# Ordering the Pool engine's pacing memsets with their own semaphore in the attention and mixture-of-experts kernel

A Trainium2 kernel in raw Bass, reviewed for correctness before it was run.

## The reference

~~~python
import numpy as np
import jax
import jax.numpy as jnp
def _softmax(x, axis=-1):
    return jax.nn.softmax(x, axis=axis)
def _gelu(x):
    return jax.nn.gelu(x, approximate=True)
def _silu(x):
    return jax.nn.silu(x)
def _sigmoid(x):
    return jax.nn.sigmoid(x)
def _layernorm(x, axis=-1, eps=1e-05):
    m = jnp.mean(x, axis=axis, keepdims=True)
    v = jnp.var(x, axis=axis, keepdims=True)
    return (x - m) / jnp.sqrt(v + eps)
def _scatter_add(tgt, idx, src, axis=0):
    return tgt.at[idx].add(src)
def _segment_sum(src, seg, n):
    return jax.ops.segment_sum(src, seg, n)
kernel_name = 'mk_xattn_ffn_d1_seqx_r8_1b0d84'
def setup_inputs(seed: int=0):
    np.random.seed(seed)
    _w = jnp.asarray
    def _rec_inputs():
        import jax
        import jax.numpy as jnp
        _rk = jax.random.key(seed)
        x = -0.0005207 + 1.001 * jax.random.normal(jax.random.fold_in(_rk, 1), (64, 64, 256), jnp.float32)
        _lenS = 64 - jax.random.randint(jax.random.fold_in(_rk, 7), (64,), 0, max(1, 64 // 4) + 1, jnp.int32)
        _lenS2 = 64 - jax.random.randint(jax.random.fold_in(_rk, 8), (64,), 0, max(1, 64 // 4) + 1, jnp.int32)
        _ctx_2048P = jax.random.normal(jax.random.fold_in(_rk, 12), (64, 16, 256), jnp.float32)
        _ctx_2048c = jax.random.dirichlet(jax.random.fold_in(_rk, 512), 0.3 * jnp.ones((16,), jnp.float32), (64, 64))
        _ctx_2048t = jnp.einsum('bsk,bkd->bsd', _ctx_2048c, _ctx_2048P)
        _ctx_2048t = _ctx_2048t * jax.lax.rsqrt(jnp.mean(jnp.square(_ctx_2048t)) + 1e-12) * 0.953939
        ctx_2048 = -5.72187e-05 + 0.999849 * (_ctx_2048t + 0.3 * jax.random.normal(jax.random.fold_in(_rk, 612), (64, 64, 256), jnp.float32))
        _validS = jnp.arange(64)[None, :] < _lenS[:, None]
        _validS2 = jnp.arange(64)[None, :] < _lenS2[:, None]
        _causal = jnp.tril(jnp.ones((64, 64), dtype=bool))
        mask_BxSx4224_bf0 = jnp.logical_not(jnp.ones((64, 64, 528), dtype=bool))
        return (x, ctx_2048, mask_BxSx4224_bf0)
    x, ctx_2048, mask_BxSx4224_bf0 = _rec_inputs()
    def _L0_xattn_setup():
        import jax, jax.numpy as jnp
        import numpy as np
        import math
        DIM = 256
        B, Q_LEN, KV_LEN = (8, 128, 512)
        key = jax.random.key(seed)
        ks = jax.random.split(key, 8)
        x = jax.random.normal(ks[0], (B, Q_LEN, DIM), dtype=jnp.float32)
        mask = jnp.zeros((B, Q_LEN, KV_LEN + Q_LEN), dtype=bool)
        k_cache = jax.random.normal(ks[1], (B, KV_LEN, DIM), dtype=jnp.float32)
        v_cache = jax.random.normal(ks[2], (B, KV_LEN, DIM), dtype=jnp.float32)
        scale = 1.0 / math.sqrt(DIM)
        wq = jax.random.normal(ks[3], (DIM, DIM), dtype=jnp.float32) * scale
        wk = jax.random.normal(ks[4], (DIM, DIM), dtype=jnp.float32) * scale
        wv = jax.random.normal(ks[5], (DIM, DIM), dtype=jnp.float32) * scale
        wo = jax.random.normal(ks[6], (DIM, DIM), dtype=jnp.float32) * scale
        return {'x': x, 'mask': mask, 'k_cache': k_cache, 'v_cache': v_cache, 'wq': wq, 'wk': wk, 'wv': wv, 'wo': wo}
    _L0_xattn_all = _L0_xattn_setup()
    _L0_xattn_in = {k: v for k, v in _L0_xattn_all.items() if k in ('wq', 'wk', 'wv', 'wo')}
    del _L0_xattn_all
    def _L0_ffn_setup():
        import jax, jax.numpy as jnp
        import numpy as np
        B, S, H = (1, 128, 256)
        E, F, FS = (32, 96, 512)
        TOP_K = 4
        SCALE = 0.02
        key = jax.random.key(seed)
        ks = jax.random.split(key, 9)
        return {'hidden_states': jax.random.normal(ks[0], (B, S, H), jnp.float32), 'router_weight': jax.random.normal(ks[1], (E, H), jnp.float32) * SCALE, 'w_gate': jax.random.normal(ks[2], (E, H, F), jnp.float32) * SCALE, 'w_up': jax.random.normal(ks[3], (E, H, F), jnp.float32) * SCALE, 'w_down': jax.random.normal(ks[4], (E, F, H), jnp.float32) * SCALE, 'sw_gate': jax.random.normal(ks[5], (H, FS), jnp.float32) * SCALE, 'sw_up': jax.random.normal(ks[6], (H, FS), jnp.float32) * SCALE, 'sw_down': jax.random.normal(ks[7], (FS, H), jnp.float32) * SCALE, 'sgate_w': jax.random.normal(ks[8], (H, 1), jnp.float32) * SCALE}
    _L0_ffn_all = _L0_ffn_setup()
    _L0_ffn_in = {k: v for k, v in _L0_ffn_all.items() if k in ('router_weight', 'w_gate', 'w_up', 'w_down', 'sw_gate', 'sw_up', 'sw_down', 'sgate_w')}
    del _L0_ffn_all
    return {'x': x, 'ctx_2048': ctx_2048, 'mask_BxSx4224_bf0': mask_BxSx4224_bf0, 'L0_xattn_wq': _L0_xattn_in['wq'], 'L0_xattn_wk': _L0_xattn_in['wk'], 'L0_xattn_wv': _L0_xattn_in['wv'], 'L0_xattn_wo': _L0_xattn_in['wo'], 'L0_ffn_router_weight': _L0_ffn_in['router_weight'], 'L0_ffn_w_gate': _L0_ffn_in['w_gate'], 'L0_ffn_w_up': _L0_ffn_in['w_up'], 'L0_ffn_w_down': _L0_ffn_in['w_down'], 'L0_ffn_sw_gate': _L0_ffn_in['sw_gate'], 'L0_ffn_sw_up': _L0_ffn_in['sw_up'], 'L0_ffn_sw_down': _L0_ffn_in['sw_down'], 'L0_ffn_sgate_w': _L0_ffn_in['sgate_w']}
def reference(x, ctx_2048, mask_BxSx4224_bf0, L0_xattn_wq, L0_xattn_wk, L0_xattn_wv, L0_xattn_wo, L0_ffn_router_weight, L0_ffn_w_gate, L0_ffn_w_up, L0_ffn_w_down, L0_ffn_sw_gate, L0_ffn_sw_up, L0_ffn_sw_down, L0_ffn_sgate_w):
    import jax
    import jax.numpy as jnp
    def _L0_xattn_ref(x, mask, k_cache, v_cache, wq, wk, wv, wo):
        import jax, jax.numpy as jnp
        import numpy as np
        import math
        DIM = 256
        B, Q_LEN, KV_LEN = (8, 128, 512)
        q = jnp.einsum('bsd,ed->bse', x, wq)
        k_new = jnp.einsum('bsd,ed->bse', x, wk)
        v_new = jnp.einsum('bsd,ed->bse', x, wv)
        k = jnp.concatenate([k_cache, k_new], axis=1)
        v = jnp.concatenate([v_cache, v_new], axis=1)
        scale = 1.0 / math.sqrt(q.shape[-1])
        scores = jnp.einsum('bqd,bkd->bqk', q, k) * scale
        attn = jax.nn.softmax(scores, axis=-1)
        out = jnp.einsum('bqk,bkd->bqd', attn, v)
        return jnp.einsum('bqd,ed->bqe', out, wo)
    def _L0_ffn_ref(hidden_states, router_weight, w_gate, w_up, w_down, sw_gate, sw_up, sw_down, sgate_w):
        import jax, jax.numpy as jnp
        import numpy as np
        B, S, H = (1, 128, 256)
        E, F, FS = (32, 96, 512)
        TOP_K = 4
        SCALE = 0.02
        b, s, h = hidden_states.shape
        x = hidden_states.reshape(-1, h)
        T = x.shape[0]
        logits = x @ router_weight.T
        probs = jax.nn.softmax(logits.astype(jnp.float32), axis=-1)
        topv, topi = jax.lax.top_k(probs, TOP_K)
        topv = topv / jnp.sum(topv, axis=-1, keepdims=True)
        topv = topv.astype(probs.dtype)
        combine = jnp.zeros((T, E), probs.dtype).at[jnp.arange(T)[:, None], topi].add(topv)
        g = jnp.einsum('th,ehf->etf', x, w_gate)
        u = jnp.einsum('th,ehf->etf', x, w_up)
        act = jax.nn.silu(g) * u
        out = jnp.einsum('te,etf,efh->th', combine, act, w_down)
        shared = jax.nn.silu(x @ sw_gate) * (x @ sw_up) @ sw_down
        out = out + jax.nn.sigmoid(x @ sgate_w) * shared
        return out.reshape(b, s, h)
    x = x + _L0_xattn_ref(_layernorm(x, axis=-1), mask_BxSx4224_bf0, ctx_2048, ctx_2048, L0_xattn_wq, L0_xattn_wk, L0_xattn_wv, L0_xattn_wo)
    x = x + _L0_ffn_ref(_layernorm(x, axis=-1), L0_ffn_router_weight, L0_ffn_w_gate, L0_ffn_w_up, L0_ffn_w_down, L0_ffn_sw_gate, L0_ffn_sw_up, L0_ffn_sw_down, L0_ffn_sgate_w)
    return x
_drawn_inputs = setup_inputs
def setup_inputs(seed=0):
    import zlib
    import numpy as np
    out = dict(_drawn_inputs(seed))
    spreads = {}
    factors = {'L0_ffn_router_weight': 8.0,
     'L0_ffn_w_gate': 8.0,
     'L0_ffn_w_up': 8.0,
     'L0_ffn_w_down': 8.0,
     'L0_ffn_sw_gate': 4.911,
     'L0_ffn_sw_up': 4.829,
     'L0_ffn_sw_down': 4.861,
     'L0_ffn_sgate_w': 8.0}
    for name, (base, spread) in spreads.items():
        noise = np.random.default_rng([zlib.crc32(name.encode()), seed]).standard_normal(out[name].shape)
        drawn = base * np.exp(spread * noise) if base else spread * noise
        out[name] = jnp.asarray(drawn.astype(out[name].dtype))
    for name, factor in factors.items():
        out[name] = (out[name] * factor).astype(out[name].dtype)
    return out
~~~

## The kernel before

This version failed with a data race:

~~~text
RaceCondition: Single-core race (core 0)
WRITE(pause) without proper synchronization with prior op WRITE(pause) which is Pool instruction #119, but this WRITE is only synchronized with Pool instructions through #116.
Prior Instruction I-1884 :  PL Memset out=[dt.float32@pause_set:[[64, 128], [1, 64]]] mode=Const constant=0 
Current Instruction I-1885 :  PL Memset out=[dt.float32@pause_set:[[64, 128], [1, 64]]] mode=Const constant=0 
~~~

Parts that the change does not touch are left out, as marked.

~~~python
from contextlib import ExitStack
import numpy as np
import concourse.bass as bass
from concourse import mybir
ALU = mybir.AluOpType
ACT = mybir.ActivationFunctionType
AXIS = mybir.AxisListType
F32 = mybir.dt.float32
F32R = mybir.dt.float32r
BF16 = mybir.dt.bfloat16
F16 = mybir.dt.float16
I32 = mybir.dt.int32
U32 = mybir.dt.uint32
P = 128
D = 256
DC = D // P
SEQ = 64
EXPERTS = 32
TOP = 4
F = 96
FS = 512
EPS = 1e-5
SCALE = 1.0 / 16.0
ROW = D + 2 * TOP
RING = 6
BLOCK_SCATTERS = 2 * TOP
def build_xattn_moe(nc, x, ctx, ctx_t, wq_t, wk_t, wv_t, wo_t, router_t, w_gate_up, w_down,
                    sw_gate_up, sw_down, sent, returned, out):
    tokens = x.shape[0]
    tiles = tokens // P
    blocks = tiles // 2
    slot_tiles = tokens * TOP // P + EXPERTS
    pairs = slot_tiles // 2
    groups = tokens // 512
    GT = 4
    FB = FS // P
    EARLY = 3
    WITHIN = 9
    SENT_A_STEP = 7
    SENT_WITHIN = 12
    DOWNS = 4
    YR = 4
    assert blocks >= RING and pairs % 4 == 0 and tokens * TOP == tiles * P * TOP
    x_v = x.rearrange("(t p) d -> p t d", p=P)
    ctx_v = ctx.rearrange("(t p) d -> p t d", p=P)
    ctx_t_v = ctx_t.rearrange("(c p) t -> p c t", p=P)
    out_v = out.rearrange("(t p) d -> p t d", p=P)
    sent_head = sent.rearrange("(e r) w -> r e w", r=tokens)[0:P]
    returned_v = returned[P * slot_tiles:P * slot_tiles + tokens * TOP].rearrange("(t p k) d -> p t k d", p=P, k=TOP)
    with ExitStack() as stack:
        def sb(name, shape, dt=F32):
            return stack.enter_context(nc.sbuf_tensor(name, shape, dt))
        def sem(name):
            return stack.enter_context(nc.semaphore(name))
        def under(*parts):
            with ExitStack() as passing:
                return [passing.enter_context(nc.sbuf_tensor(name, [P, words], dt))
                        for name, words, dt in parts]
        def by_chunk(which, n=0):
            return which[:, n * DC * D:(n + 1) * DC * D].rearrange("p (c e) -> p c e", c=DC)
        def by_tile(which, n=0):
            return which[:, n * 2 * D:(n + 1) * 2 * D].rearrange("p (j d) -> p j d", j=2)
        resid = sb("resid", [P, tiles, D])
        hnt = sb("hnt", [P, DC, tokens])
        w_gu = sb("w_gu", [P, DC, EXPERTS, 2 * F])
        ws_gu = sb("ws_gu", [P, DC, 2 * FS])
        ws_d = sb("ws_d", [P, FB, D])
        wr = sb("wr", [P, DC, EXPERTS + 1])
        ident = sb("ident", [P, P])
        plain, split = under(("att_plain", 12 * 512, F32), ("att_split", 4 * 512, F32R))
        arena = sb("arena", [P, 8192])
        w_dn = arena[0:F, 0:EXPERTS * D].rearrange("f (e d) -> f e d", e=EXPERTS)
        picked = [arena[:, 2048 * n:2048 * n + 2048].rearrange("p (t k d) -> p t k d", t=2, k=TOP)
                  for n in range(YR)]
        xn = by_tile(plain, 0)
        ctx_sb = [by_tile(plain, 1 + n) for n in range(2)]
        ctxt_sb = [by_chunk(plain, 3 + n) for n in range(2)]
        qt, kt = by_chunk(plain, 5), by_chunk(plain, 6)
        v_sb = [by_tile(plain, 7 + n) for n in range(2)]
        probs = plain[:, 9 * 512:10 * 512].rearrange("p (j s k) -> p j s k", j=2, s=2)
        probst = plain[:, 10 * 512:11 * 512].rearrange("p (j s q) -> p j s q", j=2, s=2)
        xnt_hi, xnt_lo, ot_hi, ot_lo = (by_chunk(split, n) for n in range(4))
        (w_plain,) = under(("w_plain", 4 * 512, F32))
        act_t = sb("act_t", [P, FB, 512])
        w_att = [by_chunk(w_plain, n) for n in range(4)]
        w_hi_all, w_lo_all = under(("w_hi_all", 4 * 512, F32R), ("w_lo_all", 4 * 512, F32R))
        arena2 = sb("arena2", [P, 4096])
        w_hi = [by_chunk(w_hi_all, n) for n in range(4)]
        w_lo = [by_chunk(w_lo_all, n) for n in range(4)]
        gt = [arena2[:, 512 * n:512 * n + 512].rearrange("p (s c q) -> p s c q", s=2, c=DC)
              for n in range(2)]
        down_e = [arena2[:, 1024 + 512 * n:1536 + 512 * n].rearrange("p (s d) -> p s d", s=2)
                  for n in range(DOWNS)]
        gate_e = arena2[:, 3072:3264].rearrange("p (s f) -> p s f", s=2)
        act_e = arena2[:, 3264:3456].rearrange("p (s f) -> p s f", s=2)
        act_et = arena2[0:F, 3456:3712].rearrange("p (s q) -> p s q", s=2)
        tile_owner = arena2[:, 3712:3712 + slot_tiles]
        tile_at = arena2[0:EXPERTS, 1024:1024 + slot_tiles]
        tile_here = arena2[0:EXPERTS, 1024 + slot_tiles:1024 + 2 * slot_tiles]
        tile_from = arena2[0:EXPERTS, 1536:1536 + slot_tiles]
        tile_new = arena2[0:EXPERTS, 1536 + slot_tiles:1536 + 2 * slot_tiles]
        tile_named = arena2[:, 2048:2048 + slot_tiles]
        rows = sb("rows", [P, RING, 2, ROW])
        no_row = rows[:, RING - 1, 0, :]
        stats = sb("stats", [P, 2, 6])
        moments = sb("moments", [P, 2, 2])
        rstd = sb("rstd", [P, 2])
        h_stats = sb("h_stats", [P, 2, 6])
        h_moments = sb("h_moments", [P, 2, 2])
        h_rstd = sb("h_rstd", [P, 2])
        var_eps = sb("var_eps", [P, 2])
        h_var_eps = sb("h_var_eps", [P, 2])
        neg_half = sb("neg_half", [P, 2])
        first_exp = sb("first_exp", [P, 1])
        negmax = sb("negmax", [P, 2])
        rowsum = sb("rowsum", [P, 2])
        rinv = sb("rinv", [P, 2])
        logits = sb("logits", [P, tiles, EXPERTS + 1])
        shared_gate = sb("shared_gate", [P, tiles])
        gate_den = sb("gate_den", [P, tiles])
        top_val = sb("top_val", [P, tiles, 8])
        top_idx = [sb(f"top_idx{n}", [P, 2, 8], U32) for n in range(2)]
        pause = sb("pause", [P, 64])
        top_diff = sb("top_diff", [P, tiles, TOP])
        top_sum = sb("top_sum", [P, tiles])
        combine = sb("combine", [P, tiles, TOP])
        iota_e = sb("iota_e", [P, EXPERTS])
        place_no = sb("place_no", [P, tiles, TOP])
        before = sb("before", [P, P], F16)
        ones_h = sb("ones_h", [P, P], F16)
        onehot = sb("onehot", [P, 2, TOP, EXPERTS], F16)
        chosen = [sb(f"chosen{n}", [P, 2, EXPERTS], F16) for n in range(2)]
        taken = [sb(f"taken{n}", [P, 2, EXPERTS], F16) for n in range(2)]
        slot_prod = sb("slot_prod", [P, 2, TOP, EXPERTS])
        slot = sb("slot", [P, tiles, TOP], I32)
        upto = sb("upto", [EXPERTS, EXPERTS])
        ones_e = sb("ones_e", [EXPERTS, P])
        region = sb("region", [EXPERTS, 1])
        lane = sb("lane", [EXPERTS, 1])
        lanes_after = sb("lanes_after", [P, 1])
        slot_no = sb("slot_no", [P, slot_tiles])
        count_ci = sb("count_ci", [EXPERTS, 1], I32)
        padded_ci = sb("padded_ci", [EXPERTS, 1], I32)
        padded_c = sb("padded_c", [EXPERTS, 1])
        last_c = sb("last_c", [EXPERTS, 1])
        ends_c = sb("ends_c", [EXPERTS, 1])
        starts_c = sb("starts_c", [EXPERTS, 1])
        shift_c = sb("shift_c", [EXPERTS, 1])
        tile_row = sb("tile_row", [P, slot_tiles], I32)
        tile_expert = sb("tile_expert", [P, slot_tiles], I32)
        meant = sb("meant", [P, 4, TOP])
        meant_no = sb("meant_no", [P, 4, TOP])
        back_to = sb("back_to", [P, 4])
        back = sb("back", [P, slot_tiles], I32)
        psum = [stack.enter_context(nc.psum_tensor(f"bank{i}", [P, 512], F32)) for i in range(8)]
        b_t, b_q, b_k, b_v, b_s, b_p, b_o, b_y = psum
        logit_view = b_p[:, 0:2 * (EXPERTS + 1)].rearrange("p (j e) -> p j e", j=2)
        pos_view = b_q[:, 0:2 * EXPERTS].rearrange("p (j e) -> p j e", j=2)
        count_view = b_p[0:EXPERTS, 400:401]
        ends_view = b_p[0:EXPERTS, 404:405]
        from_view, new_view = b_p[:, 0:slot_tiles], b_p[:, slot_tiles:2 * slot_tiles]
        gt_banks = (b_t, b_p)
        gu_view = b_q[:, 0:4 * F].rearrange("p (s f) -> p s f", s=2)
        gate_banks, up_banks, sum_banks = (b_q, b_s), (b_k, b_v), (b_y, b_o)
        S = {n: sem(n) for n in (
            "consts", "dve_consts", "no_rows", "shared_w", "expert_w", "down_w",
            "x_stats", "x_moments", "x_var", "x_rstd", "xn_ready", "xnt_psum", "xnt_ready", "xnt_lo_ready",
            "w_hi_ready", "w_lo_ready",
            "q_psum", "qt_ready", "k_psum", "kt_ready", "v_psum", "v_ready",
            "scores_psum", "negmax_ready", "probs_ready", "probst_psum", "probst_ready",
            "o_psum", "ot_ready", "ot_lo_ready", "y_psum", "rinv_ready", "attended",
            "h_stats_s", "h_moments_s", "h_var_s", "h_rstd_s", "hn_ready", "hnt_psum", "hnt_ready",
            "logits_psum", "logits_ready", "named_ready", "early_gate", "top_val_ready", "top_idx_ready",
            "onehot_ready", "chosen_ready", "taken_ready", "pos_psum", "pos_read", "slot_ready",
            "count_psum", "ends_psum", "table_psum", "route_dve", "route_act", "tables_ready",
            "gt_psum", "gt_ready", "gu_psum", "gate_e_ready", "act_e_ready",
            "act_et_psum", "act_et_ready", "down_psum", "down_ready",
            "meant_ready", "meant_no_ready", "back_to_ready", "back_ready",
            "sg_psum", "su_psum", "silu_ready", "shared_act", "shared_psum", "shared_added",
            "pick_step", "out_done")}
        w_in = [sem(f"{w}_in") for w in ("wq", "wk", "wv", "wo", "router")]
        x_in = [sem(f"x_in{u}") for u in range(2)]
        ctx_in = [sem(f"ctx_in{u}") for u in range(2)]
        ctxt_in = [sem(f"ctxt_in{u}") for u in range(2)]
        rows_sent = [sem(f"rows_sent{u}") for u in range(RING)]
        tile_in = [sem(f"tile_in{u}") for u in range(RING)]
        down_sent = [sem(f"down_sent{u}") for u in range(DOWNS)]
        picked_in = [sem(f"picked_in{u}") for u in range(YR)]
        POOL_CONSTS = 17
        DVE_CONSTS = 2
        MARK = {"diffs": 1, "padded": 5, "from": 14, "gate_den": 18}
        LAST = EARLY - 1
        def wait(eng, name, count):
            if count > 0:
                eng.wait_ge(S[name], count)
        def there(b):
            return 0 <= b < blocks
        def tile_of(t):
            return resid[:, t, :]
        def weighed_by(g, f):
            if g < EARLY:
                return 0
            due = (FB * (g - EARLY) + f + 1) * (tiles // 2) // (FB * (groups - EARLY) - 1)
            return min(due, tiles // 2)
        block = stack.enter_context(nc.Block())
        @block.sync
        def _(sp):
            def load_x(b):
                u, n = b % 2, b // 2
                if n > 0:
                    sp.wait_ge(x_in[u], 16 * n)
                sp.dma_start(resid[:, 2 * b:2 * b + 2, :], x_v[:, 2 * b:2 * b + 2, :]) \
                    .then_inc(x_in[u], 16)
            def load_ctx_t(b):
                wait(sp, "scores_psum", b - 1)
                sp.dma_start(ctxt_sb[b % 2], ctx_t_v[:, :, 256 * b:256 * b + 256]) \
                    .then_inc(ctxt_in[b % 2], 16)
            def load_ctx(b):
                wait(sp, "o_psum", b - 1)
                sp.dma_start(ctx_sb[b % 2], ctx_v[:, 2 * b:2 * b + 2, :]).then_inc(ctx_in[b % 2], 16)
            load_x(0)
            for n in range(-2, blocks):
                if there(n + 3):
                    load_x(n + 3)
                if there(n + 2):
                    load_ctx_t(n + 2)
                if there(n + 1):
                    load_ctx(n + 1)
                if n == 0:
                    sp.wait_ge(S["consts"], POOL_CONSTS)
                    sp.dma_start(sent_head, no_row.unsqueeze(1).broadcast_to([P, EXPERTS, ROW])) \
                        .then_inc(S["no_rows"], 16)
                if n in (8, 9):
                    c = n - 8
                    sp.dma_start(ws_gu[:, c, :], sw_gate_up[:, c, :]).then_inc(S["shared_w"], 16)
                if n == 10:
                    sp.dma_start(ws_d[:, :, :], sw_down).then_inc(S["shared_w"], 16)
                if n >= 0:
                    e = EXPERTS // blocks
                    sp.dma_start(w_gu[:, :, e * n:e * n + e, :], w_gate_up[:, :, e * n:e * n + e, :]) \
                        .then_inc(S["expert_w"], 16)
            sp.wait_ge(S["y_psum"], blocks)
            sp.dma_start(w_dn, w_down).then_inc(S["down_w"], 16)
            sp.wait_ge(S["tables_ready"], 1)
            for u in range(RING):
                sp.wait_ge(rows_sent[u], 16 * BLOCK_SCATTERS * len(range(u, blocks, RING)))
            for pair in range(pairs):
                u = pair % RING
                _, at = nc.values_load_multi_w_load_instructions(
                    tile_row[0:1, 2 * pair:2 * pair + 2], engines=[mybir.EngineType.SP],
                    min_val=0, max_val=EXPERTS * tokens - P,
                    skip_runtime_bounds_check_because="a tile's first row is a row of an expert's "
                                                      "region, at most its count less a tile on")
                wait(sp, "gt_psum", pair - RING + 1)
                wait(sp, "back_ready", (pair - RING) // 2 + 1)
                for s in range(2):
                    sp.dma_start(rows[:, u, s, :], sent[bass.ds(at[s], P), :]) \
                        .then_inc(tile_in[u], 16)
            sp.wait_ge(S["down_psum"], pairs)
            for u in range(DOWNS):
                sp.wait_ge(down_sent[u], 32 * (pairs // DOWNS))
            for i in range(tiles // 2):
                wait(sp, "pick_step", 2 * TOP * (i - YR + 1))
                sp.dma_start(picked[i % YR], returned_v[:, 2 * i:2 * i + 2, :, :]) \
                    .then_inc(picked_in[i % YR], 16)
            sp.wait_ge(S["pick_step"], TOP * tiles)
            for t in range(tiles - GT, tiles):
                sp.wait_ge(S["shared_added"], t + 1)
                sp.dma_start(out_v[:, t, :], tile_of(t)).then_inc(S["out_done"], 16)
            sp.wait_ge(S["out_done"], 16 * (groups - 1 + GT))
        @block.gpsimd
        def _(pool):
            c = S["consts"]
            pool.memset(ident[:, :], 0.0).then_inc(c, 1)
            pool.memset(before[:, :], 1.0).then_inc(c, 1)
            pool.memset(upto[:, :], 1.0).then_inc(c, 1)
            pool.memset(no_row, 0.0).then_inc(c, 1)
            pool.wait_ge(c, 4)
            pool.affine_select(out=ident[:, :], in_=ident[:, :], compare_op=ALU.not_equal, fill=1.0,
                               base=0, pattern=[[-1, P]], channel_multiplier=1).then_inc(c, 1)
            pool.affine_select(out=before[:, :], in_=before[:, :], compare_op=ALU.is_ge, fill=0.0,
                               base=-1, pattern=[[1, P]], channel_multiplier=-1).then_inc(c, 1)
            pool.affine_select(out=upto[:, :], in_=upto[:, :], compare_op=ALU.is_ge, fill=0.0,
                               base=0, pattern=[[1, EXPERTS]], channel_multiplier=-1).then_inc(c, 1)
            pool.iota(iota_e[:, :], [[1, EXPERTS]], base=0, channel_multiplier=0,
                      allow_small_or_imprecise_dtypes=True).then_inc(c, 1)
            pool.iota(place_no[:, :, :], [[P * TOP, tiles], [1, TOP]], base=P * slot_tiles, channel_multiplier=TOP,
                      allow_small_or_imprecise_dtypes=True).then_inc(c, 1)
            pool.iota(taken[0][:, 0, :], [[tokens // P, EXPERTS]], base=0, channel_multiplier=0,
                      allow_small_or_imprecise_dtypes=True).then_inc(c, 1)
            pool.memset(ones_h[:, :], 1.0).then_inc(c, 1)
            pool.iota(slot_no[:, :], [[P, slot_tiles]], base=0, channel_multiplier=1,
                      allow_small_or_imprecise_dtypes=True).then_inc(c, 1)
            pool.iota(region[:, :], [[0, 1]], base=0, channel_multiplier=tokens,
                      allow_small_or_imprecise_dtypes=True).then_inc(c, 1)
            pool.iota(lane[:, :], [[0, 1]], base=0, channel_multiplier=1,
                      allow_small_or_imprecise_dtypes=True).then_inc(c, 1)
            pool.iota(lanes_after[:, :], [[0, 1]], base=P - 1, channel_multiplier=-1,
                      allow_small_or_imprecise_dtypes=True).then_inc(c, 1)
            pool.memset(ones_e[:, :], 1.0).then_inc(c, 1)
            pool.memset(neg_half[:, :], -0.5).then_inc(c, 1)
            pool.wait_ge(c, POOL_CONSTS)
            def inverse_root(b, mo, mo_sem, var, var_sem, rs, rs_sem):
                wait(pool, mo_sem, b + 1)
                pool.tensor_scalar(var[:, :], mo[:, :, 1], EPS, None, ALU.add).then_inc(S[var_sem], 1)
                wait(pool, var_sem, b + 1)
                pool.tensor_tensor(rs[:, :], var[:, :], neg_half[:, :], ALU.pow) \
                    .then_inc(S[rs_sem], 1)
            def name(b):
                wait(pool, "top_idx_ready", b + 1)
                pool.tensor_scalar(rows[:, b % RING, :, D:D + TOP],
                                   top_idx[b % 2][:, :, 0:TOP].bitcast(I32), 1.0, None, ALU.add) \
                    .then_inc(S["named_ready"], 1)
            def number(b):
                wait(pool, "hn_ready", b + 1)
                pool.tensor_copy(rows[:, b % RING, :, D + TOP:ROW], place_no[:, 2 * b:2 * b + 2, :]) \
                    .then_inc(S["named_ready"], 1)
            sends = [(b, j, k) for b in range(blocks) for j in range(2) for k in range(TOP)]
            sent_now = [0]
            def send():
                b, j, k = sends[sent_now[0]]
                sent_now[0] += 1
                u = b % RING
                if b == 0:
                    pool.wait_ge(S["no_rows"], 16)
                wait(pool, "named_ready", 2 * b + 2)
                wait(pool, "slot_ready", b + 1)
                pool.indirect_dma_start(
                    out=sent,
                    out_offset=bass.IndirectOffsetOnAxis(ap=slot[:, 2 * b + j, k:k + 1], axis=0),
                    in_=rows[:, u, j, :], in_offset=None).then_inc(rows_sent[u], 16)
            def breathe(times=2):
                for _ in range(times):
                    pool.memset(pause[:, :], 0.0)
            def may_send(n):
                return sent_now[0] < len(sends) and sends[sent_now[0]][0] <= n - 4
            for n in range(-2, blocks + 4):
                if n == WITHIN:
                    for _ in range(SENT_WITHIN):
                        send()
                        breathe()
                for turn in range(SENT_A_STEP):
                    if may_send(n):
                        send()
                        if turn in (0, 5):
                            breathe(1)
                    if turn == 1 and there(n - 3):
                        number(n - 3)
                    if turn == 2 and there(n + 2):
                        inverse_root(n + 2, moments, "x_moments", var_eps, "x_var", rstd, "x_rstd")
                    if turn == 4 and there(n - 3):
                        name(n - 3)
                if there(n - 1):
                    inverse_root(n - 1, h_moments, "h_moments_s", h_var_eps, "h_var_s", h_rstd,
                                 "h_rstd_s")
            while sent_now[0] < len(sends):
                send()
                breathe()
            for pair in range(pairs):
                u = pair % DOWNS
                wait(pool, "back_ready", pair // 2 + 1)
                wait(pool, "down_ready", pair + 1)
                for s in range(2):
                    t = 2 * pair + s
                    pool.indirect_dma_start(
                        out=returned,
                        out_offset=bass.IndirectOffsetOnAxis(ap=back[:, t:t + 1], axis=0),
                        in_=down_e[u][:, s, :], in_offset=None).then_inc(down_sent[u], 16)
        @block.scalar
        def _(act):
            for w, src, there_sem in zip((*w_att, wr[:, :, :]), (wq_t, wk_t, wv_t, wo_t, router_t), w_in):
                act.dma_start(w, src.rearrange("(c p) e -> p c e", p=P)).then_inc(there_sem, 16)
            act.wait_ge(S["dve_consts"], DVE_CONSTS)
            act.activation(first_exp[:, :], first_exp[:, :], ACT.Exp)
            def weight_hi(n):
                act.wait_ge(w_in[n], 16)
                act.copy(w_hi[n], w_att[n]).then_inc(S["w_hi_ready"], 1)
            def shared_silu(g, f):
                wait(act, "shared_psum", g)
                wait(act, "sg_psum", FB * g + f + 1)
                act.activation(act_t[:, f, :], gate_banks[f % 2][:, :], ACT.Silu) \
                    .then_inc(S["silu_ready"], 1)
            weight_hi(0)
            weight_hi(1)
            for n in range(-1, blocks + 2):
                if there(n + 1):
                    wait(act, "v_psum", n + 1)
                    wait(act, "xnt_psum", n + 2)
                    act.copy(xnt_hi.rearrange("p c t -> p (c t)"), b_t[:, :]).then_inc(S["xnt_ready"], 1)
                    if n == -1:
                        weight_hi(2)
                        weight_hi(3)
                if n == WITHIN:
                    act.activation(gate_den[:, 0:GT], logits[:, 0:GT, EXPERTS], ACT.Exp, scale=-1.0) \
                        .then_inc(S["early_gate"], 1)
                    for f in range(FB):
                        shared_silu(0, f)
                if there(n - 1):
                    wait(act, "probst_psum", n)
                    act.copy(probst.rearrange("p j s q -> p (j s q)"), b_p[:, :]) \
                        .then_inc(S["probst_ready"], 1)
                if there(n):
                    scores = b_s[:, :].rearrange("p (j s k) -> p j s k", j=2, s=2)
                    wait(act, "rinv_ready", n)
                    wait(act, "negmax_ready", n + 1)
                    for j in range(2):
                        for h in range(2):
                            part = slice(SEQ * h, SEQ * h + SEQ)
                            last = act.activation(probs[part, j, :, part], scores[part, j, :, part],
                                                  ACT.Exp, bias=negmax[part, j:j + 1],
                                                  accum_out=rowsum[part, j:j + 1])
                    last.then_inc(S["probs_ready"], 1)
                if there(n + 1):
                    wait(act, "q_psum", n + 2)
                    act.activation(qt.rearrange("p c t -> p (c t)"), b_q[:, :], ACT.Copy, scale=SCALE) \
                        .then_inc(S["qt_ready"], 1)
                if n >= blocks - 1:
                    shared_silu(1, n - (blocks - 1))
                if there(n - 1):
                    wait(act, "y_psum", n - 1)
                    wait(act, "o_psum", n)
                    act.copy(ot_hi.rearrange("p c t -> p (c t)"), b_o[:, :]).then_inc(S["ot_ready"], 1)
                if there(n + 1):
                    wait(act, "k_psum", n + 2)
                    act.copy(kt.rearrange("p c t -> p (c t)"), b_k[:, :]).then_inc(S["kt_ready"], 1)
                if there(n - 2):
                    b = n - 2
                    wait(act, "hnt_psum", b + 1)
                    act.copy(hnt[:, :, 256 * b:256 * b + 256],
                             b_t[:, :].rearrange("p (c t) -> p c t", c=DC)).then_inc(S["hnt_ready"], 1)
                if there(n + 1):
                    b = n + 1
                    wait(act, "o_psum", b - 1)
                    wait(act, "v_psum", b + 1)
                    act.copy(v_sb[b % 2].rearrange("p j d -> p (j d)"), b_v[:, :]) \
                        .then_inc(S["v_ready"], 1)
                if there(n - 2):
                    b = n - 2
                    wait(act, "logits_psum", b + 1)
                    act.copy(logits[:, 2 * b:2 * b + 2, :], logit_view).then_inc(S["logits_ready"], 1)
            shared_silu(1, 3)
            act.wait_ge(S["route_dve"], MARK["diffs"])
            act.activation(combine[:, :, :], top_diff[:, :, :], ACT.Exp).then_inc(S["route_act"], 1)
            act.activation(gate_den[:, :], logits[:, :, EXPERTS], ACT.Exp, scale=-1.0) \
                .then_inc(S["route_act"], 1)
            for f in range(FB):
                shared_silu(LAST, f)
            def expert_gt(pair):
                wait(act, "gu_psum", pair - 1)
                wait(act, "gt_psum", pair + 1)
                act.copy(gt[pair % 2].rearrange("p s c q -> p (s c q)"), gt_banks[pair % 2][:, :]) \
                    .then_inc(S["gt_ready"], 1)
            def expert_silu(pair):
                wait(act, "act_e_ready", pair)
                wait(act, "gu_psum", pair + 1)
                act.activation(gate_e, gu_view[:, :, 0:F], ACT.Silu).then_inc(S["gate_e_ready"], 1)
            expert_gt(0)
            expert_gt(1)
            for pair in range(pairs):
                expert_silu(pair)
                if pair + 2 < pairs:
                    expert_gt(pair + 2)
            def store(g):
                act.wait_ge(S["pick_step"], TOP * GT * (g + 1))
                act.wait_ge(S["shared_added"], GT * (g + 1))
                act.dma_start(out_v[:, GT * g:GT * (g + 1), :], resid[:, GT * g:GT * (g + 1), :]) \
                    .then_inc(S["out_done"], 16)
            stored = 0
            for g in range(EARLY, groups):
                for f in range(FB):
                    shared_silu(g, f)
                    if f == FB - 2:
                        while stored < min(g, weighed_by(g - 1, FB - 1) // 2):
                            store(stored)
                            stored += 1
            while stored < groups - 1:
                store(stored)
                stored += 1
        @block.tensor
        def _(pe):
            pe.wait_ge(S["consts"], POOL_CONSTS)
            pe.wait_ge(S["dve_consts"], DVE_CONSTS)
            def three_products(out_view, column, stationary, moving, late_sem=None, count=0):
                terms = [(0, 0), (0, 1), (1, 0)] if column else [(0, 0), (1, 0), (0, 1)]
                for n, (s_part, m_part) in enumerate(terms):
                    if n == 2 and late_sem is not None:
                        wait(pe, late_sem, count)
                    for c in range(DC):
                        last = pe.matmul(out_view, stationary(s_part, c), moving(m_part, c),
                                         start=(n == 0 and c == 0), stop=(n == 2 and c == DC - 1))
                return last
            def shared_products(g, f, bank, first_column, done):
                at = first_column + P * f
                for c in range(DC):
                    last = pe.matmul(bank[:, :], ws_gu[:, c, at:at + P],
                                     hnt[:, c, 512 * g:512 * g + 512],
                                     start=(c == 0), stop=(c == DC - 1))
                last.then_inc(S[done], 1)
            def shared_gate_up(g, f):
                wait(pe, "silu_ready", FB * g + f - 1)
                shared_products(g, f, gate_banks[f % 2], 0, "sg_psum")
                wait(pe, "shared_act", FB * g + f - 1)
                shared_products(g, f, up_banks[f % 2], FS, "su_psum")
            def shared_down(g):
# ... lines 505 to 523 left out
            for n in range(-1, blocks + 3):
# ... lines 525 to 559 left out
                if there(n - 1):
                    b = n - 1
                    wait(pe, "logits_ready", b - 1)
                    wait(pe, "probs_ready", b + 1)
                    for j in range(2):
# ... lines 565 to 622 left out
                if there(n - 2):
# ... lines 624 to 627 left out
                    for j in range(2):
                        at = 256 * b + P * j
                        for c in range(DC):
                            last = pe.matmul(logit_view[:, j, :], hnt[:, c, at:at + P],
                                             wr[:, c, :], start=(c == 0), stop=(c == DC - 1))
                    last.then_inc(S["logits_psum"], 1)
                if there(n - 3):
                    b = n - 3
# ... lines 636 to 728 left out
        def _(dve):
# ... lines 730 to 762 left out
            for n in range(-2, blocks + 3):
                if n == WITHIN:
                    dve.wait_ge(S["early_gate"], 1)
                    dve.tensor_scalar(gate_den[:, 0:GT], gate_den[:, 0:GT], 1.0, None, ALU.add) \
                        .then_inc(S["early_gate"], 1)
                    dve.wait_ge(S["early_gate"], 2)
                    dve.reciprocal(shared_gate[:, 0:GT], gate_den[:, 0:GT]).then_inc(S["early_gate"], 1)
                    for f in range(FB):
                        shared_mul(0, f)
                    dve.wait_ge(S["early_gate"], 3)
                    shared_add(0)
                if there(n - 1):
# ... lines 775 to 785 left out
                if there(n - 3):
                    b = n - 3
                    wait(dve, "top_val_ready", b + 1)
                    wait(dve, "named_ready", 2 * (b - 1))
                    for j in range(2):
                        last = dve.max_index(top_idx[b % 2][:, j, :], top_val[:, 2 * b + j, :],
                                             logits[:, 2 * b + j, 0:EXPERTS])
                    last.then_inc(S["top_idx_ready"], 1)
                if there(n - 2):
                    b = n - 2
# ... lines 796 to 802 left out
                if there(n - 3):
                    b = n - 3
                    wait(dve, "top_idx_ready", b + 1)
                    wait(dve, "slot_ready", b)
                    whole = [P, 2, TOP, EXPERTS]
# ... lines 808 to 882 left out
                if there(n - 2):
                    b = n - 2
                    wait(dve, "logits_ready", b + 1)
                    for j in range(2):
                        last = dve.max(top_val[:, 2 * b + j, :], logits[:, 2 * b + j, 0:EXPERTS])
                    last.then_inc(S["top_val_ready"], 1)
                if n in (blocks - 1, blocks, blocks + 1):
                    shared_mul(1, n - (blocks - 1))
# ... lines 891 to 1039 left out
_OUT = ((64, 64, 256), "float32")
def kernel(x, ctx_2048, mask_BxSx4224_bf0, L0_xattn_wq, L0_xattn_wk, L0_xattn_wv, L0_xattn_wo,
# ... lines 1042 to 1069 left out
    args = {name: nc.dram_tensor(name, a.shape, mybir.dt.from_np(a.dtype), kind="ExternalInput").ap()
            for name, a in arrays.items()}
    tokens = xs.shape[0]
    sent = nc.dram_tensor("sent", (EXPERTS * tokens, ROW), F32, kind="Internal").ap()
    returned = nc.dram_tensor("returned", (2 * tokens * TOP + EXPERTS * P, width), F32, kind="Internal").ap()
    out = nc.dram_tensor("out", (tokens, width), F32, kind="ExternalOutput").ap()
# ... lines 1076 to 1079 left out
~~~

## The change

The Pool engine spaces out its indirect scatters with short memsets of a scratch tile, `pause`. The change gives these memsets a semaphore, `breath`. Each memset waits until all earlier ones have completed and then adds one, so two writes of `pause` are never in flight together. The rest of the schedule stays as it was.

~~~diff
--- before.py
+++ after.py
@@ -169,9 +169,9 @@
             "q_psum", "qt_ready", "k_psum", "kt_ready", "v_psum", "v_ready",
             "scores_psum", "negmax_ready", "probs_ready", "probst_psum", "probst_ready",
             "o_psum", "ot_ready", "ot_lo_ready", "y_psum", "rinv_ready", "attended",
             "h_stats_s", "h_moments_s", "h_var_s", "h_rstd_s", "hn_ready", "hnt_psum", "hnt_ready",
-            "logits_psum", "logits_ready", "named_ready", "early_gate", "top_val_ready", "top_idx_ready",
+            "logits_psum", "logits_ready", "named_ready", "early_gate", "breath", "top_val_ready", "top_idx_ready",
             "onehot_ready", "chosen_ready", "taken_ready", "pos_psum", "pos_read", "slot_ready",
             "count_psum", "ends_psum", "table_psum", "route_dve", "route_act", "tables_ready",
             "gt_psum", "gt_ready", "gu_psum", "gate_e_ready", "act_e_ready",
             "act_et_psum", "act_et_ready", "down_psum", "down_ready",
@@ -316,8 +316,9 @@
                 pool.tensor_copy(rows[:, b % RING, :, D + TOP:ROW], place_no[:, 2 * b:2 * b + 2, :]) \
                     .then_inc(S["named_ready"], 1)
             sends = [(b, j, k) for b in range(blocks) for j in range(2) for k in range(TOP)]
             sent_now = [0]
+            breaths = [0]
             def send():
                 b, j, k = sends[sent_now[0]]
                 sent_now[0] += 1
                 u = b % RING
@@ -330,9 +331,11 @@
                     out_offset=bass.IndirectOffsetOnAxis(ap=slot[:, 2 * b + j, k:k + 1], axis=0),
                     in_=rows[:, u, j, :], in_offset=None).then_inc(rows_sent[u], 16)
             def breathe(times=2):
                 for _ in range(times):
-                    pool.memset(pause[:, :], 0.0)
+                    wait(pool, "breath", breaths[0])
+                    pool.memset(pause[:, :], 0.0).then_inc(S["breath"], 1)
+                    breaths[0] += 1
             def may_send(n):
                 return sent_now[0] < len(sends) and sends[sent_now[0]][0] <= n - 4
             for n in range(-2, blocks + 4):
                 if n == WITHIN:
~~~

## The check

The check is the build for the chip, then a run in the instruction-level simulator with its race detector on. The run must end, and the outputs must be finite and agree with the reference within bounds. The ways it can end:

A. it passes
B. a data race: two accesses to the same memory (SBUF, PSUM or DRAM) that nothing orders, a PSUM bank conflict among them
C. a semaphore race: a wait that different increments can meet, or an increment or clear that is not ordered with a wait and can change what the wait sees
D. deadlock or hang: instructions wait on each other for ever, whether the build finds the cycle, the simulator stops, or the run times out
E. NaN or inf turns up in an output or on the way
F. wrong values: finite, but they differ from the reference by more than the check allows
G. a read of memory that was never written or still holds another tile's data, or an access out of bounds
H. the build refuses the kernel: no space, an operand or instruction that the hardware rules do not allow, or a check of the builder such as low-precision accumulation
I. the chip stops the program with an error

## The review, before the run

**The changed lines.** `breathe` now does `wait(pool, "breath", breaths[0])`, then the memset with `.then_inc(S["breath"], 1)`, then `breaths[0] += 1`. Memset k waits for k completions, and only Pool increments the semaphore.
- The first memset has count 0, so `wait` emits nothing.
- Steps 4 to 8 give 10 breaths, step 9 gives 24 + 1, steps 10 to 19 give 20, and the last ten sends give 20. The total is 75, and every wait is met by earlier memsets.
- `pause` has its own allocation and no visible reader. The write race on it is closed.
- There are 80 named semaphores and 31 in lists, 111 in all.

**How far the old run got.** Up to the end of step 8, Pool issues 112 instructions: 17 constants, 20 before sends start, and 5 × 15. The reported pair is two adjacent memsets. It lies three instructions after the last self-awaited one (`var`, `rs`, scatter, memset). That fits the first double `breathe()` at `n == WITHIN`, step 9. Nothing in that report shows that the other engines have passed their own `WITHIN` sections.

**Pool at step 9.** 35 scatters are out, and 12 more reach block 5. They need `named_ready` 12, from steps up to 8, and `slot_ready` 6, from DVE's step 8. Pool does not block itself. The ring counts agree: `rows_sent[0]` gets 3 × 128, and SP waits for that.

**Least trusted: shared weights against step 9.** SP loads `ws_gu` under `if n in (8, 9)`, with `c = n - 8`. Chunk 1 is therefore issued in SP's step 9, after `load_ctx(10)`. That call runs `wait(sp, "o_psum", b - 1)`, which is `o_psum >= 9`. ACT's `wait(act, "o_psum", n)` before it copies block n-1 shows one increment a block, so 9 means that block 8 is done.

Block 8's output product needs `probst` of block 8. ACT makes that copy at its own n = 9, under `if there(n - 1)`. In the same trip, `if n == WITHIN` comes earlier and runs `shared_silu(0, f)` for f = 0 to 3. The first call waits for `sg_psum >= 1`.

`sg_psum` is incremented by the last matmul of `shared_products`. That matmul reads `ws_gu[:, c, at:at + P]` at c = 1. The chain closes:
- SP holds chunk 1 behind `o_psum >= 9`.
- PE's block 8 output waits for ACT's `probst` copy.
- ACT sits before that copy, waiting for `sg_psum`.
- PE cannot give `sg_psum` without chunk 1.

No visible line loads `ws_gu` elsewhere, and each queue runs its waits in order. Any placement of PE's shared products leaves the cycle, as long as PE waits for its weights. If PE did not wait, it would read unwritten bytes or race with the DMA.

`ws_d` has a similar difficulty. It is loaded at SP step 10, behind `scores_psum >= 11` and `o_psum >= 10`. DVE's step 9 runs `shared_add(0)`, whose input must come from a product with `ws_d`.

**Checked and found safe.**
- `early_gate`: ACT gives 1, DVE gives 2 and 3, and DVE waits in that order.
- `named_ready`: `2 * (b - 1)` is reached exactly after `name(b - 2)`.
- `out_done`: 7 stores from ACT and 4 from SP make 176, which is the final wait.
- `down_sent`: 20 pairs × 32 for each buffer matches the wait.
- Overlays: `arena` covers 32 KiB of attention buffers, and `w_dn` is loaded only after `y_psum` reaches `blocks`.
- Numerics and layout are unchanged. The omitted PE and DVE lines cannot be checked.

A 0.10, B 0.04, C 0.01, D 0.79, E 0.01, F 0.02, G 0.02, H 0.005, I 0.005

Forecast: D

## The result

The version deadlocked.

~~~text
DeadlockException: Deadlock detected!
simulate(): machine quiescent with 15 timeline(s) still parked — deadlock:
  core 0 I-11729: parked on SemWait { wait: SyncWait { sync_type: semaphore, id: 174, ant_name: Some("silu_ready"), wait_mode: sem_ge_imm, wait_value: Some(1), wait_reg: None }, receive_overhead_ns: 11 }
  core 0 I-127: parked on SemWait { wait: SyncWait { sync_type: semaphore, id: 122, ant_name: Some("scores_psum"), wait_mode: sem_ge_imm, wait_value: Some(10), wait_reg: None }, receive_overhead_ns: 0 }
  core 0 I-2006: parked on SemWait { wait: SyncWait { sync_type: semaphore, id: 107, ant_name: Some("x_moments"), wait_mode: sem_ge_imm, wait_value: Some(12), wait_reg: None }, receive_overhead_ns: 35 }
  core 0 I-2008: parked on DeviceAcquire { device: Engine { engine: Pool, component: WAIT_STAGE }, role: OTHER, parts: DeviceParts { mask: 65535, mode: 0 } }
  core 0 I-2010: parked on DeviceAcquire { device: Engine { engine: Pool, component: WAIT_STAGE }, role: OTHER, parts: DeviceParts { mask: 65535, mode: 0 } }
  core 0 I-2012: parked on DeviceAcquire { device: Engine { engine: Pool, component: WAIT_STAGE }, role: OTHER, parts: DeviceParts { mask: 65535, mode: 0 } }
  core 0 I-2014: parked on DeviceAcquire { device: Engine { engine: Pool, component: WAIT_STAGE }, role: OTHER, parts: DeviceParts { mask: 65535, mode: 0 } }
  core 0 I-2016: parked on DeviceAcquire { device: Engine { engine: Pool, component: WAIT_STAGE }, role: OTHER, parts: DeviceParts { mask: 65535, mode: 0 } }
  core 0 I-3454: parked on SemWait { wait: SyncWait { sync_type: semaphore, id: 172, ant_name: Some("sg_psum"), wait_mode: sem_ge_imm, wait_value: Some(1), wait_reg: None }, receive_overhead_ns: 8 }
  core 0 I-3456: parked on DeviceAcquire { device: Engine { engine: Activation, component: WAIT_STAGE }, role: OTHER, parts: DeviceParts { mask: 65535, mode: 0 } }
  core 0 I-3458: parked on DeviceAcquire { device: Engine { engine: Activation, component: WAIT_STAGE }, role: OTHER, parts: DeviceParts { mask: 65535, mode: 0 } }
  core 0 I-3460: parked on DeviceAcquire { device: Engine { engine: Activation, component: WAIT_STAGE }, role: OTHER, parts: DeviceParts { mask: 65535, mode: 0 } }
  core 0 I-3462: parked on DeviceAcquire { device: Engine { engine: Activation, component: WAIT_STAGE }, role: OTHER, parts: DeviceParts { mask: 65535, mode: 0 } }
  core 0 I-3464: parked on DeviceAcquire { device: Engine { engine: Activation, component: WAIT_STAGE }, role: OTHER, parts: DeviceParts { mask: 65535, mode: 0 } }
[cut]
~~~

## The repair

A later version passed the same check. Against the failing version:

~~~diff
--- before.py
+++ after.py
@@ -224,22 +224,22 @@
                     load_x(n + 3)
                 if there(n + 2):
                     load_ctx_t(n + 2)
                 if there(n + 1):
                     load_ctx(n + 1)
                 if n == 0:
                     sp.wait_ge(S["consts"], POOL_CONSTS)
                     sp.dma_start(sent_head, no_row.unsqueeze(1).broadcast_to([P, EXPERTS, ROW])) \
                         .then_inc(S["no_rows"], 16)
-                if n in (8, 9):
-                    c = n - 8
+                if n in (3, 4):
+                    c = n - 3
                     sp.dma_start(ws_gu[:, c, :], sw_gate_up[:, c, :]).then_inc(S["shared_w"], 16)
-                if n == 10:
+                if n == 5:
                     sp.dma_start(ws_d[:, :, :], sw_down).then_inc(S["shared_w"], 16)
                 if n >= 0:
                     e = EXPERTS // blocks
                     sp.dma_start(w_gu[:, :, e * n:e * n + e, :], w_gate_up[:, :, e * n:e * n + e, :]) \
                         .then_inc(S["expert_w"], 16)
             sp.wait_ge(S["y_psum"], blocks)
             sp.dma_start(w_dn, w_down).then_inc(S["down_w"], 16)
             sp.wait_ge(S["tables_ready"], 1)
             for u in range(RING):
~~~

## Why

**The lines.** SP loads the shared gate and up weights with `if n in (8, 9):` and `c = n - 8`, so chunk 1 of `ws_gu` is issued in SP's trip 9. ACT and DVE take the products of those weights in their own trip 9, under `if n == WITHIN`, where `WITHIN = 9`. Within a trip, SP runs `load_x(n + 3)`, `load_ctx_t(n + 2)` and `load_ctx(n + 1)` before it reaches the weight load.

**Where each engine stopped.**
- **SP** is parked on `scores_psum` 10. `load_ctx_t` waits for `b - 1`, so b = 11 and n = 9. Chunk 1 stands later in that same trip and was never issued.
- **ACT** is parked on `sg_psum` 1. `shared_silu` waits for `FB * g + f + 1`, which is 1 only for g = 0, f = 0: the first call under `if n == WITHIN`.
- **`silu_ready` 1** is given by the ACT activation that follows that wait. The waiter fits DVE's `shared_mul(0, 0)`, whose body is left out. It is not PE in `shared_gate_up(0, 2)`, because, with f taken in order, `shared_products` for f = 0 comes earlier in PE's queue and would already have given `sg_psum` 1.
- **Pool** is parked on `x_moments` 12. `inverse_root` waits for `b + 1`, so b = 11 and n = 9. No printed line gives that value; it fits DVE, whose lines for it are left out.

**The cycle.** `sg_psum` 1 comes from the last matmul of a loop over c that reads `ws_gu[:, c, at:at + P]`, so PE needs chunk 1. SP holds chunk 1 behind the scores of block 9. By ACT's shown lines, `qt` and `kt` of block 9 were copied in its trip 8, which it has left, and the exponentials of block 8's scores were taken there too. So PE itself most likely sits before those scores, on weights that, in the lines shown, SP alone loads. SP waits for PE and PE waits for SP. ACT, DVE and Pool queue up behind them.

The message is cut after 14 of 15 entries and PE's own entry is not among them. The PE lines that call the shared products and compute the scores are left out too, so PE's half is inferred. The repair supports it: it moves only these three loads, leaves every other wait as it was, and passes.

**The change under review** has no part in this. `inverse_root(11)` comes at turn 2 of Pool's trip 9, after 25 breaths of that trip. Pool passed them all and stopped on another semaphore. The load order was already in the earlier version, whose run ended at the race on `pause`.

**The repair.** `if n in (3, 4):` puts chunk 1 behind `scores_psum >= 5` and `o_psum >= 4`. `if n == 5:` puts `ws_d` behind `scores_psum >= 6` and `o_psum >= 5`. ACT copies `probst` of block 4 in its trip 5, so by the lines shown none of these values needs anything from a trip 9. The edge from the weights back to trip 9 is gone, which is a cure. `ws_gu` and `ws_d` have their own allocations, so an earlier load overwrites nothing. `c = n - 3` only keeps the chunk index right.

**Not settled.** No run moves `ws_gu` alone. `ws_d` stood in SP's trip 10, behind `scores_psum >= 11` and `o_psum >= 10`, while DVE calls `shared_add(0)` in its trip 9. That looks like a further cycle of the same form, but it was not run.

## On a chip

A chip would hang as well: the Trainium skill's page on debugging hangs gives an unsatisfiable set of semaphore waits as a cause of kernel hangs, and these waits are in the kernel's own instruction queues. The execute would end in a timeout with no output; no run on a chip is shown.

## The review in hindsight

The review forecast D and named the right cause: chunk 1 of `ws_gu` is issued in SP's trip 9 while the other engines need it in theirs. What decided it was putting SP's weight load and ACT's `shared_silu(0, f)` into the same trip and reading what stands before each.

One step is incomplete. "SP loads `ws_gu` under `if n in (8, 9)`, with `c = n - 8`. Chunk 1 is therefore issued in SP's step 9, after `load_ctx(10)`." It took `o_psum >= 9` as the wait that stops SP. In the same trip `load_ctx_t(n + 2)` comes earlier and waits for `scores_psum >= 10`, and that is where the run parked. The printed order of the three load calls shows it.

The cycle drawn through `o_psum`, ACT's `probst` copy and `sg_psum` still holds by the code, but as a second hold that SP never reached. The one that fits where SP parked is shorter and, with PE's half inferred, runs directly between SP and PE.

The review also read the old race report rightly: it did not take that report as a sign that the other engines had got through trip 9.

## What to carry to other kernels

When a queue prefetches both per-trip data and one-off weights, list every wait that stands before the weight load in its trip, in code order, with its value. Compare the trip in which those values become available with the first trip that uses the weights. If a value needs work that follows the first use, the load must not stand behind that wait in its queue: issue it before the wait, for example in an earlier trip; check then that the earlier load overwrites nothing still in use. A run that stopped at an earlier fault says nothing about the waits behind it, so check them again once that fault is fixed.
